# A change to a kernel

A Trainium2 kernel in raw Bass. Each change is traced through the code before it is run; then its result is given, and at the end why.

## The inputs

The reference program's inputs, by name, type and shape:

~~~text
x: float32 [4, 512, 512]
ctx_1024: float32 [4, 512, 256]
L0_attn_w_q: float32 [512, 512]
L0_attn_w_k: float32 [512, 512]
L0_attn_w_v: float32 [512, 512]
L0_attn_w_o: float32 [512, 512]
L0_xattn_in_proj_w: float32 [512, 256]
L0_xattn_conv_w: float32 [512, 4]
L0_xattn_conv_b: float32 [512]
L0_xattn_x_proj_w: float32 [48, 512]
L0_xattn_dt_proj_w: float32 [512, 16]
L0_xattn_dt_proj_b: float32 [512]
L0_xattn_A_log: float32 [512, 16]
L0_xattn_D: float32 [512]
L0_ffn_router_w: float32 [8, 512]
L0_ffn_w_gate: float32 [8, 352, 512]
L0_ffn_w_up: float32 [8, 352, 512]
L0_ffn_w_down: float32 [8, 512, 352]
~~~

## The kernel

This version passes the check below. Parts that the changes do not touch are left out, as marked.

~~~python
from contextlib import ExitStack
import concourse.bass as bass
from concourse import mybir
P = 128
NB, S, E = 4, 512, 512
KT = E // P
TOK = NB * S
TT = TOK // P
TB = S // P
HD, HG = 32, 4
NG = 4
NST = 16
# ... lines 13 to 17 left out
XR = 3 * NBC + DR
TURNS = NB * NG
NE, FI = 8, 352
FK = 3
# ... lines 22 to 27 stand in the diff
W_UP = 16.0
CHUNKS = 2 * NE
FRONT_DVE, JOIN_DVE = 27, 29
ALU = mybir.AluOpType
ACT = mybir.ActivationFunctionType
AX = mybir.AxisListType.X
F32 = mybir.dt.float32
BF16 = mybir.dt.bfloat16
I32 = mybir.dt.int32
U32 = mybir.dt.uint32
F16 = mybir.dt.float16
# ... lines 39 to 50 left out
class Chain:
    def __init__(self, eng, sem):
        self.eng, self.sem, self.done, self.at, self.n, self.per = eng, sem, 0, 0, 0, None
    def turn(self, i, per):
        self.at, self.n, self.per = i * per + self.done, 0, per
# ... lines 56 to 58 left out
        self.at = self.done
    def mark(self, ins):
        ins.then_inc(self.sem, 1)
        self.n += 1
        if self.per is None:
            self.done, self.at, self.n = self.done + 1, self.done + 1, 0
        return self.at + self.n
    def link(self, ins):
        self.eng.wait_ge(self.sem, self.mark(ins))
def apart(eng, steps):
    eng.sem_inc(steps, 1)
def decoder_layer(nc, x, ctx_t, w_attn_t, in_w_t, ssm_par, xp_t, dt_w_t, router_t, wg_t, wu_t, wd_t,
                  k_square, k_sel, k_shift, k_head, k_route, out):
    x_tok = x.rearrange("b (t p) c -> b p t c", p=P)
    with ExitStack() as ctx:
        base = (nc.sbuf_base + 63) // 64 * 64
        def at(name, offset, shape, dt):
            return nc.alloc_sbuf_tensor_at(name, shape, dt, offset=base + int(offset))
        def psum(name, shape, dt):
            return ctx.enter_context(nc.psum_tensor(name, shape, dt))
        def sem(name):
            return ctx.enter_context(nc.semaphore(name))
        o = 0
        def take(name, shape, dt, size):
            nonlocal o
            t = at(name, o, shape, dt)
            o += size
            return t
# ... lines 87 to 105 left out
        xqT = take("xqT", [P, KT, TOK], BF16, 16 * KB)
        scale_row = take("scale_row", [P, TOK], F32, 8 * KB)
        assert o <= 86 * KB, o
        f_junk = at("f_junk", 0, [P, KT, E], F32)
        f_xc = at("f_xc", 8 * KB, [P, TB, E], F32)
        f_xm = at("f_xm", 16 * KB, [P, TB, E], F32)
        f_xq = at("f_xq", 24 * KB, [P, TB, E], BF16)
# ... lines 113 to 117 left out
        w_stage = at("w_stage", 88 * KB, [P, 4, KT, E], F32)
        in_w = at("in_w", 126 * KB, [P, KC, E], F32)
        h = at("h", 124 * KB, [P, NH, S], F32)
        xp_w = at("xp_w", 130 * KB, [P, NG, XR], F32)
# ... lines 122 to 128 stand in the diff
        j_q = at("j_q", 136 * KB, [P, TB, E], BF16)
        j_qT = at("j_qT", 140 * KB, [P, KT, S], BF16)
        j_m = at("j_m", 144 * KB, [P, 2, E], F32)
        j_g = at("j_g", 144 * KB, [P, E], F32)
        xa = at("xa", 152 * KB, [P, TT, E], F32)
# ... lines 134 to 158 left out
        clip = take("clip", [P, TB], F32, 32)
# ... lines 160 to 162 left out
        mhl = take("mhl", [P, TB, 2 * HG], BF16, 64)
        rden = take("rden", [P, HG, TB], F32, 64)
        nm2 = take("nm2", [P, TT], F32, 64)
        rs2 = take("rs2", [P, TT], F32, 64)
# ... lines 167 to 172 stand in the diff
        j_n = at("j_n", 199 * KB, [P, 2, E], F32)
        j_nT = at("j_nT", 203 * KB, [P, 2, E], F32)
        c_sq = at("c_sq", 84 * KB, [P, 4, P], F32)
        c_shift = at("c_shift", 199 * KB, [P, HG, P], F32)
# ... lines 177 to 194 stand in the diff
        pr = take("pr", [P, TT, NE], F32, 512)
        m16 = take("m16", [P, TT], F32, 64)
        z16 = take("z16", [P, TT], F32, 64)
        top8 = take("top8", [P, TT, 8], F32, 512)
        ix8 = take("ix8", [P, TT, 8], U32, 512)
        ixf = take("ixf", [P, 2, TT], F32, 128)
# ... lines 201 to 210 left out
        cmp = take("cmp", [P, TILES, NE], F32, 1280)
        tef = take("tef", [P, TILES], F32, 192)
        c_route = take("c_route", [P, TT * NE + NE * TT + TILES * NE], F32, 2304)
        assert o <= 146 * KB, o / KB
        iota_e = c_route[:, 0:TT * NE].rearrange("p (t e) -> p t e", e=NE)
        keep_c = c_route[:, TT * NE:2 * TT * NE].rearrange("p (e t) -> p e t", t=TT)
        tile_no = c_route[:, 2 * TT * NE:].rearrange("p (j e) -> p j e", e=NE)
        bank = [psum(f"bank{i}", [P, 512], F32) for i in range(8)]
# ... lines 219 to 227 stand in the diff
        d_zero, d_route = sem("d_zero"), sem("d_route")
        consts, zeroed = sem("consts"), sem("zeroed")
        wabs_done, wsum_done, wt_done = sem("wabs_done"), sem("wsum_done"), sem("wt_done")
        dve_steps, act_steps, pool_steps = sem("dve_steps"), sem("act_steps"), sem("pool_steps")
        dve_own, act_own, pool_own = sem("dve_own"), sem("act_own"), sem("pool_own")
        f_stats, f_rstd, f_centred, f_quant, f_tr, f_trev, f_diag, f_row, f_rowev = map(
            sem, ("f_stats", "f_rstd", "f_centred", "f_quant", "f_tr", "f_trev", "f_diag", "f_row", "f_rowev"))
        f_in, f_inev, f_conv, f_silu, f_xd, f_xdev, f_tap = map(
            sem, ("f_in", "f_inev", "f_conv", "f_silu", "f_xd", "f_xdev", "f_tap"))
        d_rows = [sem(f"d_rows{b}") for b in range(NB)]
        d_B = [sem(f"d_B{s}") for s in range(NBB)]
        d_C = [sem(f"d_C{s}") for s in range(NCC)]
        dt_ps, dt_abs, dt_exp, dt_u1, dt_ln, dt_relu, dt_done, du_done = map(
            sem, ("dt_ps", "dt_abs", "dt_exp", "dt_u1", "dt_ln", "dt_relu", "dt_done", "du_done"))
        dA_done, dBu_pool, dBu_dve, dup_done, scan_done, hC_done, y_acc, y_ev, Du_done = map(
            sem, ("dA_done", "dBu_pool", "dBu_dve", "dup_done", "scan_done", "hC_done", "y_acc",
                  "y_ev", "Du_done"))
        q_ps, q_ev, k_ps, k_ev, v_ps, v_ev, s_ps, max_done, mhl_done, mT_ps, mT_ev = map(
            sem, ("q_ps", "q_ev", "k_ps", "k_ev", "v_ps", "v_ev", "s_ps", "max_done", "mhl_done",
                  "mT_ps", "mT_ev"))
        q16_done, k16_done, qz_done = sem("q16_done"), sem("k16_done"), sem("qz_done")
        st_ps, exp_done, pv_done, o_ev, dtw_ev = map(sem, ("st_ps", "exp_done", "pv_done", "o_ev", "dtw_ev"))
        main_done = sem("main_done")
        d_jx, j_used, j_quant, j_tr, j_trev, j_proj, j_x1, j_stats, j_rstd, j_silu, j_zt, j_gate = map(
            sem, ("d_jx", "j_used", "j_quant", "j_tr", "j_trev", "j_proj", "j_x1", "j_stats", "j_rstd",
                  "j_silu", "j_zt", "j_gate"))
        j_stats2, j_rstd2, j_nm2, j_norm, j_nt, j_ntev, j_lg, j_lgev = map(
            sem, ("j_stats2", "j_rstd2", "j_nm2", "j_norm", "j_nt", "j_ntev", "j_lg", "j_lgev"))
        r_c, r_exp, r_mask, r_rank, r_slots, r_norm = map(
            sem, ("r_c", "r_exp", "r_mask", "r_rank", "r_slots", "r_norm"))
        sc_done = [sem(f"sc_done{i}") for i in range(4)]
        d_wg, d_wu, d_wd = sem("d_wg"), sem("d_wu"), sem("d_wd")
        d_ex = [sem("d_ex0"), sem("d_ex1")]
        d_ey = [sem("d_ey0"), sem("d_ey1")]
        hi_done, w_split, e_hi = sem("hi_done"), sem("w_split"), sem("e_hi")
# ... lines 263 to 269 stand in the diff
            before, n = n // NST, n % NST
            if n in DVE_DBU:
                eng.wait_ge(dBu_dve, it * NDV + (before + 1) * NDV + DVE_DBU.index(n) + 1)
            else:
# ... lines 274 to 280 left out
        def _(sp):
            def load_w(w):
                sp.dma_start(w_stage[:, w], w_attn_t[w].rearrange("(k p) o -> p k o", p=P)).then_inc(d_w[w], 16)
            def load_x(b):
                sp.dma_start(xa[:, b * TB:(b + 1) * TB], x_tok[b]).then_inc(d_x[b], 16)
# ... lines 286 to 288 left out
            sp.dma_start(c_sq[:], k_square.rearrange("k p c -> p k c")).then_inc(d_const, 16)
# ... lines 290 to 296 left out
            sp.dma_start(xp_w[:], xp_t.rearrange("(g p) c -> p g c", p=P)).then_inc(d_ssm, 16)
            sp.dma_start(rw[:], router_t.rearrange("(k p) e -> p k e", p=P)).then_inc(d_const, 16)
            for w in range(1, 4):
                load_w(w)
# ... lines 301 to 309 stand in the diff
                sp.dma_start(Cs[n % NCC][:], bc_rows[NST + n:NST + n + 1, bass.ds(b * S, S)].broadcast_to([P, S])).then_inc(d_C[n % NCC], 16)
            for b in range(NB):
                sp.wait_ge(f_xdev, b + 2)
                sp.dma_start(bc_rows[:, b * S:(b + 1) * S], xd[0:NBC, b * S:(b + 1) * S]).then_inc(d_rows[b], 16)
# ... lines 314 to 320 left out
            sp.wait_ge(f_silu, NB * NG + 2)
# ... lines 322 to 335 left out
            def load_wd(experts):
                for e in experts:
                    sp.dma_start(wd[:, e, 0:FK - 1], wd_t[e, 0:(FK - 1) * P].rearrange("(f p) o -> p f o", p=P)).then_inc(d_wd, 16)
                    sp.dma_start(wd[0:FL, e, FK - 1], wd_t[e, (FK - 1) * P:FI]).then_inc(d_wd, 16)
            for b in range(NB):
# ... lines 341 to 343 left out
                half = slice(b % 2 * NE // 2, (b % 2 + 1) * NE // 2)
                for e in range(half.start, half.stop):
# ... lines 346 to 354 left out
            for c in range(4):
                sp.wait_ge(sc_done[c], 8 * TT)
            slots_xt = slots_x.rearrange("(t p) c -> t p c", p=P)
# ... lines 358 to 372 stand in the diff
            pool.sem_inc(hC_done, NCC)
            pool.sem_inc(dBu_pool, NPL)
            def deviation(b):
# ... lines 376 to 380 left out
            def softplus_end(nx, par_, i, part):
                if part == 0:
                    pool.wait_ge(dt_u1, i)
                    own.link(nc.gpsimd.tensor_tensor(sp_ab[:], sp_u1[:], sp_one[:, 0:1].broadcast_to([P, S]), ALU.subtract))
                elif part == 1:
                    own.link(nc.gpsimd.tensor_tensor(sp_ex[:], sp_ex[:], sp_ab[:], ALU.subtract))
                elif part == 2:
                    pool.wait_ge(dt_relu, i)
                    own.link(nc.gpsimd.tensor_tensor(sp_ab[:], sp_ex[:], du[:, par_], ALU.add))
                elif part == 3:
                    pool.wait_ge(dt_ln, i)
                    own.link(nc.gpsimd.tensor_tensor(delta[:, par_], delta[:, par_], sp_ab[:], ALU.add))
                    pool.sem_inc(dt_done, 1)
                else:
                    nc.gpsimd.tensor_tensor(du[:, par_], delta[:, par_], uy[:, nx], ALU.mult).then_inc(du_done, 1)
# ... lines 396 to 399 left out
            def drive(it, n, c):
                wait_B(pool, it, n)
                pool.wait_ge(scan_done, it * NST + n - NDB + 1 + NDB)
                nc.gpsimd.tensor_tensor(dBu[:, n % NDB], du[:, c], Bs[n % NBB][:], ALU.mult).then_inc(dBu_pool, 1)
            def times_C(it, n):
# ... lines 405 to 407 left out
                nc.gpsimd.tensor_tensor(hC[:, n % NHC], h[:, n % NH], Cs[n % NCC][:], ALU.mult).then_inc(hC_done, 1)
# ... lines 409 to 430 left out
            pool.sem_inc(main_done, 1)
# ... lines 432 to 434 left out
            def rstd_2(b):
                pool.wait_ge(j_stats2, b + 1)
                nc.gpsimd.tensor_tensor(rs2[:, bass.ts(b, TB)], vare[:], halfs[:], ALU.pow).then_inc(j_rstd2, 1)
# ... lines 438 to 442 left out
            pool.wait_ge(r_slots, 1)
            pool.wait_ge(d_zero, 16)
            for t in range(TT):
                pool.wait_ge(r_norm, t + 1)
                for j in range(2):
# ... lines 448 to 462 stand in the diff
            for free, count in ((exp_done, 1), (y_ev, 1), (f_trev, 2), (f_rowev, 1), (f_inev, 2),
                                (f_xdev, 1), (f_silu, 2), (j_trev, 2), (j_ntev, 2), (d_ey[0], 16),
                                (d_ey[1], 16)):
                act.sem_inc(free, count)
            def magnitudes(w):
                act.wait_ge(d_w[w], 16)
                own.link(nc.scalar.activation(f_junk[:], w_stage[:, w], ACT.Abs, accum_out=wstat[:, 0, w:w + 1]))
                act.sem_inc(wabs_done, 1)
            magnitudes(0)
            def take_in(b, g):
                act.wait_ge(f_in, b * NG + g + 1)
                nc.scalar.activation(f_xp[:, g, DC - 1:], bank[3 + g % 2][:], ACT.Copy).then_inc(f_inev, 1)
            def first_tap(b, g):
                act.wait_ge(f_inev, b * NG + g + 3)
                act.wait_ge(f_silu, b * NG + g + 1)
                nc.scalar.activation(f_cv[:, g % 2], f_xp[:, g, 0:S], ACT.Identity, bias=par[:, g, DC:DC + 1],
                                     scale=par[:, g, 0:1]).then_inc(f_tap, 1)
            def silu_u(b, g):
                act.wait_ge(f_conv, b * NG + g + 1)
                nc.scalar.activation(uy[:, b * NG + g], f_cv[:, g % 2], ACT.Silu).then_inc(f_silu, 1)
            def take_xd(b):
                act.wait_ge(f_xd, b + 1)
                nc.scalar.activation(xd[:, bass.ts(b, S)], bank[5][0:XR, :], ACT.Copy).then_inc(f_xdev, 1)
            def front(b, before):
# ... lines 487 to 491 left out
                for t in range(TB):
                    nc.scalar.activation(f_xc[:, t], xa[:, b * TB + t], ACT.Identity,
                                         bias=nmean[:, t:t + 1]).then_inc(f_centred, 1)
# ... lines 495 to 506 left out
                for t in range(TB):
                    act.wait_ge(f_tr, b * TB + t + 1)
                    nc.scalar.activation(xqT[:, :, bass.ds(b * S + t * P, P)],
                                         bank[t % 2].bitcast(BF16)[:, 0:E].rearrange("p (k c) -> p k c", k=KT),
                                         ACT.Copy).then_inc(f_trev, 1)
# ... lines 512 to 514 left out
                nc.scalar.activation(scale_row[:, bass.ts(b, S)], bank[2][:], ACT.Copy).then_inc(f_rowev, 1)
# ... lines 516 to 521 left out
            def softplus_mid(g, i, to, part):
                if part == 0:
                    act.wait_ge(dt_ps, i)
                    nc.scalar.activation(du[:, to], ps_misc[:], ACT.Relu, bias=par[:, g, dtb:dtb + 1]).then_inc(dt_relu, 1)
                    nc.scalar.activation(sp_ab[:], ps_misc[:], ACT.Abs, bias=par[:, g, dtb:dtb + 1]).then_inc(dt_abs, 1)
# ... lines 527 to 529 left out
                elif part == 2:
                    act.wait_ge(dt_exp, i)
                    nc.scalar.activation(sp_u1[:], sp_ex[:], ACT.Copy, bias=1.0).then_inc(dt_u1, 1)
# ... lines 533 to 535 left out
            act.wait_ge(f_silu, NB * NG + 2)
# ... lines 537 to 542 left out
            act.wait_ge(d_zero, 16)
# ... lines 544 to 548 left out
            act.wait_ge(f_xdev, NB + 1)
            nc.scalar.activation(ps_du[:], du[:, 0], ACT.Copy).then_inc(dup_done, 1)
            with act.Fori(0, TURNS) as it:
                b, g = it // NG, it % NG
                for n in range(NST):
# ... lines 554 to 560 left out
                    if n == 0:
# ... lines 562 to 567 left out
                        nc.scalar.activation(q16[:], qf[:], ACT.Copy).then_inc(q16_done, 1)
                        act.wait_ge(k_ev, it + 1)
                        apart(act, act_steps)
                        nc.scalar.activation(k16[:], kf[:], ACT.Copy).then_inc(k16_done, 1)
# ... lines 572 to 577 left out
                    if n == 1:
                        nc.scalar.activation(dt_wc[:], dt_w[:, bass.ds((it + 1) % NG * P, P)], ACT.Copy).then_inc(dtw_ev, 1)
                    for hh in QZ_STEP.get(n, []):
                        nc.scalar.activation(qz[hh % 2][:], qf[:], ACT.Copy, scale=headm[:, hh:hh + 1]).then_inc(qz_done, 1)
                    if n == MT_STEP:
                        act.wait_ge(mT_ps, it + 1)
                        nc.scalar.activation(mT[0:2 * HG], ps_misc.bitcast(BF16)[0:2 * HG, 0:S], ACT.Copy).then_inc(mT_ev, 1)
# ... lines 585 to 597 left out
                nc.scalar.activation(ps_du[:], du[:, (it + 1) % 2], ACT.Copy).then_inc(dup_done, 1)
                act.wait_ge(y_acc, it * NST + NST + NHC)
                apart(act, act_steps)
                nc.scalar.activation(uy[:, it], ps_y[:], ACT.Copy).then_inc(y_ev, 1)
            act.wait_ge(y_ev, TURNS + 1)
            act.sem_inc(main_done, 1)
            def rows_back(b, t):
                act.wait_ge(j_tr, b * TB + t + 1)
                nc.scalar.activation(j_qT[:, :, t * P:(t + 1) * P],
                                     bank[t % 2].bitcast(BF16)[:, 0:E].rearrange("p (k c) -> p k c", k=KT),
                                     ACT.Copy).then_inc(j_trev, 1)
# ... lines 609 to 611 left out
            def norm(b):
                act.wait_ge(j_nm2, b * 2 + 2)
                def norm_back(t):
                    act.wait_ge(j_nt, b * TB + t + 3)
                    nc.scalar.activation(j_nT[:, t % 2], bank[5 + t % 2][:], ACT.Copy).then_inc(j_ntev, 1)
                for t in range(TB):
                    act.wait_ge(j_nt, b * TB + t + 1)
                    nc.scalar.activation(j_n[:, t % 2], xa[:, b * TB + t], ACT.Identity,
                                         bias=nm2[:, bass.ds(b * TB + t, 1)],
                                         scale=rs2[:, bass.ds(b * TB + t, 1)]).then_inc(j_norm, 1)
# ... lines 622 to 634 left out
            def high_part(c):
# ... lines 636 to 640 left out
                nc.scalar.activation(w_hi[:, c % 2], w[:, c % NE], ACT.Copy, scale=W_UP).then_inc(hi_done, 1)
# ... lines 642 to 649 left out
            high_part(3)
            act.wait_ge(r_c, 1)
            nc.scalar.activation(pr[:], pr[:], ACT.Exp).then_inc(r_exp, 1)
            act.wait_ge(r_slots, 1)
# ... lines 654 to 664 stand in the diff
                nc.scalar.activation(e_xT[:, c, 0], bank[0][:], ACT.Copy).then_inc(e_hi, 1)
            def silu(j, c):
# ... lines 667 to 675 stand in the diff
            with act.Fori(0, TILES // 2 - 1) as i:
                for c in range(2):
# ... lines 678 to 693 stand in the diff
            for free, count in ((y_acc, NHC), (pv_done, NPT), (j_zt, 1), (j_nt, 2), (e_tr, 2),
                                (e_g, 2), (e_at, 2), (e_d, 2)):
                pe.sem_inc(free, count)
            pe.wait_ge(consts, 3)
# ... lines 698 to 707 left out
            def project_xd(b):
                pe.wait_ge(f_silu, b * NG + NG + 2)
                pe.wait_ge(f_xdev, b + 1)
# ... lines 711 to 739 left out
            pe.wait_ge(f_xdev, NB + 1)
# ... lines 741 to 842 left out
            pe.sem_inc(main_done, 1)
            def rows_t(b):
                for t in range(TB):
                    pe.wait_ge(j_quant, b * TB + t + 1)
                    pe.wait_ge(j_trev, b * TB + t + 1)
# ... lines 848 to 851 left out
            def project(b):
                for t in range(TB):
                    pe.wait_ge(j_trev, b * TB + t + 3)
# ... lines 855 to 867 left out
            def route(b):
                def logits(t):
                    pe.wait_ge(j_ntev, b * TB + t + 3)
# ... lines 871 to 874 left out
                for t in range(TB):
                    pe.wait_ge(j_norm, b * TB + t + 1)
                    pe.wait_ge(j_ntev, b * TB + t + 1)
# ... lines 878 to 900 left out
            pe.wait_ge(r_slots, 1)
            def expert(j):
                return pe.value_load(tile_e[0:1, bass.ds(j, 1)], min_val=0, max_val=NE - 1)
            def rows_t(j, c, half):
                pe.wait_ge(d_ex[c], half * 16 + 16)
# ... lines 906 to 926 left out
            def down(j, c, e):
                pe.wait_ge(e_atev, j + 2)
                pe.wait_ge(e_dev, j + 1)
# ... lines 930 to 938 left out
            with pe.Fori(0, TILES // 2 - 1) as i:
# ... lines 940 to 946 left out
            rows_t(LAST, 0, LAST // 2)
            for j in (LAST - 1, LAST):
# ... lines 949 to 951 left out
            act_t(LAST, 0)
            down(LAST, 0, expert(LAST))
        @block.vector
        def _(dve):
            own = Chain(dve, dve_own)
            v = nc.vector
            for free, count in ((scan_done, NDB), (dBu_dve, NDV), (o_ev, 2), (j_x1, 2), (j_gate, 1), (j_used, 1),
                                (j_lgev, 1), (e_trev, 1), (e_act, 2), (e_atev, 1), (e_dev, 2)):
# ... lines 960 to 965 stand in the diff
            v.tensor_copy(maskK[:], c_sq[:, 2])
            v.tensor_copy(triB[:], c_sq[:, 3])
            v.tensor_copy(shift[:], c_shift[:]).then_inc(consts, 1)
            def ternary(ws, sums, w_0):
                r = slice(w_0, w_0 + ws)
                own.link(v.tensor_scalar(wstat[:, 1, r], sums, 1.0 / (E * E), 1e-5, ALU.mult, ALU.max))
                own.link(v.reciprocal(wstat[:, 2, r], wstat[:, 1, r]))
                for w in range(w_0, w_0 + ws):
                    own.link(v.tensor_scalar(w_stage[:, w], w_stage[:, w], wstat[:, 2, w:w + 1], 1.0, ALU.mult, ALU.min))
                    own.link(v.tensor_scalar(w_stage[:, w], w_stage[:, w], -1.0, ROUND, ALU.max, ALU.add))
                    v.tensor_scalar(wT[:, w], w_stage[:, w], ROUND, None, ALU.subtract).then_inc(wt_done, 1)
            def stats_x(b):
                for t in range(TB):
                    own.mark(v.bn_stats(bn6[:, t], xa[:, b * TB + t]))
                dve.wait_ge(dve_own, own.at + own.n)
                apart(dve, dve_steps)
                for t in range(TB):
                    own.mark(v.bn_aggr(mv[:, t], bn6[:, t]))
                dve.wait_ge(dve_own, own.at + own.n)
                own.mark(v.tensor_scalar(nmean[:], mv[:, :, 0], -1.0, None, ALU.mult))
                v.tensor_scalar(vare[:], mv[:, :, 1], EPS, None, ALU.add).then_inc(f_stats, 1)
            def quantise_x(b):
                dve.wait_ge(f_centred, b * TB + TB)
                own.link(v.tensor_reduce(amax[:], f_xc[:], AX, ALU.max, apply_absolute_value=True))
                dve.wait_ge(f_rstd, b + 1)
                own.link(v.tensor_tensor(clip[:], amax[:], rstd[:], ALU.mult))
                own.link(v.tensor_scalar(clip[:], clip[:], 1e-5, None, ALU.max))
                own.mark(v.tensor_scalar(dq[:, bass.ts(b, TB)], clip[:], 1.0 / 127, None, ALU.mult))
                own.link(v.reciprocal(tmp4[:], clip[:]))
                own.link(v.scalar_tensor_tensor(out=qs[:], in0=tmp4[:], scalar=127.0, in1=rstd[:], op0=ALU.mult, op1=ALU.mult))
# ... lines 996 to 1001 left out
            def convolve(b, g):
                dve.wait_ge(f_tap, b * NG + g + 1)
                for j in range(1, DC):
                    ins = v.scalar_tensor_tensor(out=f_cv[:, g % 2], in0=f_xp[:, g, j:j + S], scalar=par[:, g, j:j + 1],
# ... lines 1006 to 1032 left out
            dve.wait_ge(f_silu, NB * NG + 2)
            v.memset(mT[:], 0.0)
            v.memset(vf[:, :, :, HD:], 1.0).then_inc(vf_ones, 1)
            with dve.Fori(0, TURNS) as it:
                own.turn(it, 1 + HG)
                b, g = it // NG, it % NG
                def drive(n):
# ... lines 1040 to 1042 left out
                    v.tensor_tensor(dBu[:, n % NDB], ps_du[:], Bs[n % NBB][:], ALU.mult).then_inc(dBu_dve, 1)
                def head_out(hh):
# ... lines 1045 to 1047 left out
                    v.tensor_tensor(xa[:, bass.ts(b, TB), bass.ds(g * P + hh * HD, HD)], po[:, :, 0:HD],
                                    rden[:, hh, :, None].broadcast_to([P, TB, HD]), ALU.mult).then_inc(o_ev, 1)
                for n in range(NST):
# ... lines 1051 to 1055 left out
                    v.tensor_tensor_scan(h[:, n % NH], ps_dA[n % NDA][:], dBu[:, n % NDB], 0.0,
                                         ALU.mult, ALU.add).then_inc(scan_done, 1)
                    if n == 0:
                        dve.wait_ge(q_ps, it + 1)
                        v.scalar_tensor_tensor(out=qf[:], in0=ps_misc[:], scalar=cqk[:, 0:1],
                                               in1=scale_row[:, bass.ts(b, S)], op0=ALU.mult, op1=ALU.mult).then_inc(q_ev, 1)
                        dve.wait_ge(k_ps, it + 1)
                        v.tensor_tensor(kf[:], ps_k[:], scale_row[:, bass.ts(b, S)], ALU.mult).then_inc(k_ev, 1)
                    for m in MAX_STEP[n]:
                        hh, qt = m // TB, m % TB
                        dve.wait_ge(s_ps, it * 16 + m + 1)
                        v.tensor_reduce(mx[:, qt, hh:hh + 1], ps_max[m % 3][:, 0:(qt + 1) * P], AX, ALU.max).then_inc(max_done, 1)
# ... lines 1068 to 1076 left out
            dve.sem_inc(main_done, 1)
            def stats(b, done):
# ... lines 1079 to 1086 left out
                v.tensor_scalar(vare[:], mv[:, :, 1], EPS, None, ALU.add).then_inc(done, 1)
# ... lines 1088 to 1096 left out
            def residual(b, tiles):
                if 0 in tiles:
                    dve.wait_ge(d_jx, b * 16 + 16)
                for t in tiles:
                    dve.wait_ge(j_proj, b * TB + t + 1)
                    v.scalar_tensor_tensor(out=xa[:, b * TB + t], in0=bank[2 + t % 2][:], scalar=tmp4[:, t:t + 1],
                                           in1=j_x[:, t], op0=ALU.mult, op1=ALU.add).then_inc(j_x1, 1)
            def residual_stats(b):
                dve.wait_ge(j_x1, b * TB + TB + 2)
                dve.sem_inc(j_used, 1)
                stats(b, j_stats)
            def gate_mean(b):
                dve.wait_ge(j_rstd, b + 1)
                apart(dve, dve_steps)
                v.scalar_tensor_tensor(out=nmean[:], in0=mv[:, :, 0], scalar=-1.0, in1=rstd[:], op0=ALU.mult,
                                       op1=ALU.mult).then_inc(j_nm2, 1)
            def gated(b, quantised):
# ... lines 1114 to 1116 left out
                for t in range(TB):
                    dve.wait_ge(j_zt, b * TB + t + 2)
                    v.tensor_tensor(j_g[:], ps_z[t % 3][:], uy[:, b * TB + t], ALU.mult).then_inc(j_gate, 1)
# ... lines 1120 to 1123 left out
            def router_mean(b):
                dve.wait_ge(j_rstd2, b + 1)
                apart(dve, dve_steps)
                v.scalar_tensor_tensor(out=nm2[:, bass.ts(b, TB)], in0=mv[:, :, 0], scalar=-1.0,
                                       in1=rs2[:, bass.ts(b, TB)], op0=ALU.mult, op1=ALU.mult).then_inc(j_nm2, 1)
            def take_logits(b):
                dve.wait_ge(j_lg, b + 1)
                apart(dve, dve_steps)
                v.tensor_copy(lg[:, bass.ts(b, TB)], bank[7][:, 0:TB * NE].rearrange("p (t e) -> p t e", e=NE)).then_inc(j_lgev, 1)
# ... lines 1133 to 1168 left out
            for t in range(TT):
                own.mark(v.max(top8[:, t], pr[:, t]))
            dve.wait_ge(dve_own, own.at)
            for t in range(TT):
                own.mark(v.max_index(ix8[:, t], top8[:, t], pr[:, t]))
            dve.wait_ge(dve_own, own.at)
            own.link(v.tensor_tensor(z16[:], top8[:, :, 0], top8[:, :, 1], ALU.add))
            own.link(v.tensor_scalar(z16[:], z16[:], 1e-20, None, ALU.add))
            own.link(v.reciprocal(m16[:], z16[:]))
            for j in range(2):
                own.mark(v.tensor_tensor(w12[:, j], top8[:, :, j], m16[:], ALU.mult))
                own.link(v.tensor_copy(ixf[:, j], ix8[:, :, j]))
                own.link(v.tensor_tensor(oh[:, j], iota_e, over_e(ixf[:, j]), ALU.is_equal))
            v.tensor_tensor(ohB[:], oh[:, 0], oh[:, 1], ALU.add).then_inc(r_mask, 1)
            dve.wait_ge(r_rank, 1)
            own.link(v.tensor_copy(cnt[:], bank[1][:, 0:TT * NE].rearrange("p (t e) -> p e t", e=NE)))
            own.link(v.tensor_tensor_scan(incl[:].rearrange("p e t -> p (e t)"), c_route[:, TT * NE:2 * TT * NE],
                                          cnt[:].rearrange("p e t -> p (e t)"), 0.0, ALU.mult, ALU.add))
            own.mark(v.tensor_tensor(cnt[:], incl[:], cnt[:], ALU.subtract))
            own.mark(v.memset(ones8[:], 1.0))
            own.link(v.tensor_scalar(nt[:, 0], incl[:, :, TT - 1], 1.0 / P, 127.0 / 256, ALU.mult, ALU.add))
            own.link(v.tensor_scalar(nt[:, 1], nt[:, 0], ROUND, None, ALU.add))
            own.link(v.tensor_scalar(nt[:, 0], nt[:, 1], ROUND, None, ALU.subtract))
            own.link(v.tensor_tensor_scan(nt[:, 2], ones8[:], nt[:, 0], 0.0, ALU.mult, ALU.add))
            own.link(v.tensor_tensor(nt[:, 3], nt[:, 2], nt[:, 0], ALU.subtract))
            own.link(v.tensor_scalar(nt[:, 3], nt[:, 3], float(P), None, ALU.mult))
            own.link(v.tensor_tensor(smat[:], bank[0][:, 0:TT * NE].rearrange("p (t e) -> p t e", e=NE),
                                     cnt[:].rearrange("p e t -> p t e"), ALU.add))
            own.link(v.tensor_tensor(smat[:], smat[:], nt[:, 3:4].broadcast_to([P, TT, NE]), ALU.add))
            for j in range(2):
                own.link(v.tensor_tensor(sx[:], smat[:], oh[:, j], ALU.mult))
                own.link(v.tensor_reduce(slf[:, j], sx[:], AX, ALU.add))
# ... lines 1201 to 1207 stand in the diff
                dve.wait_ge(e_hi, j + 1)
                v.tensor_tensor(e_xT[:, c, 1], bank[0][:], e_xT[:, c, 0], ALU.subtract).then_inc(e_trev, 1)
            def act(j, c):
                dve.wait_ge(e_silu, j + 1)
                dve.wait_ge(e_at, j + 1)
                v.scalar_tensor_tensor(out=e_a[:, c], in0=bank[3 + c][:, 0:FI], scalar=1 / W_UP, in1=e_s[:, c],
                                       op0=ALU.mult, op1=ALU.mult).then_inc(e_act, 1)
            def act_back(j, c):
                dve.wait_ge(e_at, j + 3)
                dve.wait_ge(e_d, j + 1)
                v.tensor_copy(e_aT[:, c, 0:FK - 1], bank[5][:, 0:(FK - 1) * P].rearrange("p (f c) -> p f c", c=P))
                v.tensor_copy(e_aT[0:FL, c, FK - 1], bank[5][0:FL, (FK - 1) * P:FK * P]).then_inc(e_atev, 1)
            def rows_out(j, c, half):
                dve.wait_ge(e_d, j + 3)
                dve.wait_ge(d_ey[c], half * 16 + 16)
                v.tensor_copy(e_y[:, c], bank[6 + c][:]).then_inc(e_dev, 1)
            for c in range(4):
                dve.wait_ge(sc_done[c], 8 * TT)
            low_part(0, 0)
            low_part(1, 1)
            act(0, 0)
            with dve.Fori(0, TILES // 2 - 1) as i:
                for c in range(2):
                    j = i * 2 + c + 1
                    low_part(j + 1, c)
                    act_back(j - 1, c)
                    act(j, 1 - c)
                    rows_out(j - 1, c, i)
            low_part(LAST, 0)
            for j in (LAST - 1, LAST):
                act_back(j - 1, (j - 1) % 2)
                act(j, j % 2)
                rows_out(j - 1, (j - 1) % 2, (j - 1) // 2)
# ... lines 1241 to 1253 stand in the diff
    import numpy as np
    import concourse.bacc as bacc
    from concourse.bass_utils import run_bass_kernel_spmd
    f = np.float32
# ... lines 1258 to 1262 left out
    a["ssm_par"] = np.concatenate([
        np.asarray(L0_xattn_conv_w), np.asarray(L0_xattn_conv_b)[:, None], np.asarray(L0_xattn_dt_proj_b)[:, None],
        np.asarray(L0_xattn_D)[:, None], np.asarray(L0_xattn_A_log)], axis=1)
    xp = np.asarray(L0_xattn_x_proj_w)
    a["xp_t"] = np.concatenate([xp[DR:], xp[DR:], xp[DR:], xp[:DR]]).T
    a["dt_w_t"] = np.concatenate([np.zeros((3 * NBC, E), f), np.asarray(L0_xattn_dt_proj_w).T])
# ... lines 1269 to 1276 left out
    sh = np.zeros((P, HG, P), f)
# ... lines 1278 to 1280 left out
    a["k_head"] = np.repeat(np.eye(HG, dtype=f), HD, axis=0)
    keep = np.ones((NE, TT), f)
    keep[:, 0] = 0
    row = np.concatenate([np.tile(np.arange(NE, dtype=f), TT), keep.ravel(), np.repeat(np.arange(TILES, dtype=f), NE)])
# ... lines 1285 to 1293 left out
~~~

## The check

Each version is built for the chip and then run in the instruction-level simulator with its race detector on. The run must end, and the outputs must be finite and agree with the reference within bounds. A version can fail by a data race, a semaphore race, a deadlock, NaN or inf, wrong values, a read of memory that it has not written, or a refusal by the build. The simulator fills memory that was never written with NaN and refuses most reads of bytes that still belong to an earlier tile.

## Change 1, to the kernel above

~~~diff
--- before.py
+++ after.py
@@ -22,6 +22,7 @@
 FL = FI - 2 * P
 TILES = (2 * TOK) // P + NE - 1
 LAST = TILES - 1
+EW = E + 2
 EPS = 1e-5
 ROUND = 1.5 * 2.0**23
 KB = 1024
@@ -122,7 +123,7 @@
         dt_w = at("dt_w", 134 * KB, [XR, E], F32)
         Du = sp_u1
         qz = [at("qz0", 86 * KB, [P, S], F32), at("qz1", 132 * KB, [P, S], F32)]
-        zeros = at("zeros", 132 * KB, [P, E], F32)
+        zeros = at("zeros", 131.75 * KB, [P, EW], F32)
         j_z = at("j_z", 120 * KB, [P, TB, E], F32)
         j_x = at("j_x", 128 * KB, [P, TB, E], F32)
         wT = at("wT", 136 * KB, [P, 4, KT, E], BF16)
@@ -167,6 +168,7 @@
         w12 = take("w12", [P, 2, TT], F32, 128)
         slot = take("slot", [P, 2, TT], I32, 128)
         tile_e = take("tile_e", [P, TILES], I32, 192)
+        pad_p = take("pad_p", [P, 1], F32, 32)
         rw = take("rw", [P, KT, NE], F32, 128)
         assert o <= 198 * KB + 256, o / KB
         xd = at("xd", 199 * KB, [XR, TOK], F32)
@@ -177,18 +179,22 @@
         wg = at("wg", 0, [P, NE, KT, FI], F32)
         wu = at("wu", 44 * KB, [P, NE, KT, FI], F32)
         wd = at("wd", 88 * KB, [P, NE, FK, E], F32)
-        e_x = at("e_x", 136 * KB, [P, 2, E], F32)
+        e_x = at("e_x", 136 * KB, [P, 2, EW], F32)
         wg16 = at("wg16", 0, [P, NE, KT, FI, 2], F16)
         wu16 = at("wu16", 44 * KB, [P, NE, KT, FI, 2], F16)
         w_hi = at("w_hi", 146 * KB, [P, 2, KT, FI], F16)
-        e_xT = at("e_xT", 140 * KB, [P, 2, 2, E], F16)
-        e_s = at("e_s", 144 * KB, [P, 2, FI], F32)
+        e_xT = at("e_xT", 140 * KB + 64, [P, 2, 2, E], F16)
+        e_s = at("e_s", 144 * KB + 64, [P, 2, FI], F32)
         e_a = at("e_a", 147 * KB, [P, 2, FI], F32)
         e_aT = at("e_aT", 199 * KB, [P, 2, FK, P], F32)
-        e_y = at("e_y", 203 * KB, [P, 2, E], F32)
-        o_r = at("o_r", 0, [P, 4, 2, E], F32)
-        o_o = at("o_o", 20 * KB, [P, 4, E], F32)
-        j_n4 = at("j_n4", 199 * KB, [P, 4, E], F32)
+        e_y = at("e_y", 202 * KB, [P, 2, E], F32)
+        o_r = at("o_r", 0, [P, TT, 2 * E], F32)
+        o_o = at("o_o", 64 * KB, [P, TT, E], F32)
+        j_n4 = at("j_n4", 198 * KB + 768, [P, 4, EW], F32)
+        meta = at("meta", 206 * KB + 832, [P, TT, 2], F32)
+        same = at("same", 206 * KB + 960, [P, TILES], F32)
+        ids = at("ids", 207 * KB + 128, [P, TILES], I32)
+        tile_f = at("tile_f", 207 * KB + 320, [P, TILES], F32)
         ro = 136 * KB
         lg = at("lg", 198 * KB + 256, [P, TT, NE], F32)
         o = ro
@@ -219,9 +225,9 @@
         ps_misc, ps_sc, ps_o, ps_y, ps_du, ps_dA = bank[0], bank[1:3], [bank[0], bank[3]], bank[4], bank[5], bank[6:8]
         ps_k, ps_v, ps_max = bank[1], bank[2], bank[1:4]
         ps_z = bank[4:7]
-        slots_x = nc.dram_tensor("slots_x", (TILES * P, E), F32, kind="Internal").ap()
+        slots_x = nc.dram_tensor("slots_x", (TILES * P, EW), F32, kind="Internal").ap()
         bc_rows = nc.dram_tensor("bc_rows", (NBC, TOK), F32, kind="Internal").ap()
-        slots_y = nc.dram_tensor("slots_y", (TILES * P, E), F32, kind="Internal").ap()
+        pair_y = nc.dram_tensor("pair_y", (2 * TOK + P, E), F32, kind="Internal").ap()
         d_const, d_ssm, d_ctx = sem("d_const"), sem("d_ssm"), [sem("d_ctx0"), sem("d_ctx1")]
         d_w = [sem(f"d_w{i}") for i in range(4)]
         d_x = [sem(f"d_x{i}") for i in range(NB)]
@@ -263,7 +269,8 @@
         e_tr, e_trev, e_g, e_silu, e_act, e_at, e_atev, e_d, e_dev = map(
             sem, ("e_tr", "e_trev", "e_g", "e_silu", "e_act", "e_at", "e_atev", "e_d", "e_dev"))
         vf_ones = sem("vf_ones")
-        g_row = [sem(f"g_row{i}") for i in range(4)]
+        g_row = [sem(f"g_row{i}") for i in range(TT // 4)]
+        id_done = sem("id_done")
         o_done = sem("o_done")
         d_out = [sem(f"d_out{i}") for i in range(4)]
         def wait_dBu(eng, it, n):
@@ -301,9 +308,9 @@
             for b in range(1, NB):
                 load_x(b)
                 load_ctx(b)
-            sp.wait_ge(zeroed, 1)
+            sp.wait_ge(zeroed, 2)
             sp.dma_start(slots_x.rearrange("(t p) c -> p t c", p=P),
-                         zeros[:, None, :].broadcast_to([P, TILES, E])).then_inc(d_zero, 16)
+                         zeros[:, None, :].broadcast_to([P, TILES, EW])).then_inc(d_zero, 16)
             def load_B(n, b):
                 sp.dma_start(Bs[n % NBB][:], bc_rows[n:n + 1, bass.ds(b * S, S)].broadcast_to([P, S])).then_inc(d_B[n % NBB], 16)
             def load_C(n, b):
@@ -358,15 +365,21 @@
             with sp.Fori(0, TILES // 2) as i:
                 for c in range(2):
                     sp.wait_ge(e_tr, i * 2 + c + 1)
+                    sp.wait_ge(id_done, i * 2 + c + 1)
                     sp.dma_start(e_x[:, c], slots_xt[i * 2 + c]).then_inc(d_ex[c], 16)
             sp.wait_ge(e_tr, LAST + 1)
+            sp.wait_ge(id_done, LAST + 1)
             sp.dma_start(e_x[:, 0], slots_xt[LAST]).then_inc(d_ex[0], 16)
+            for c in range(2):
+                sp.wait_ge(d_ey[c], 16 * ((TILES + 1 - c) // 2) + 16)
+            for t in range(TT):
+                sp.dma_start(o_r[:, t], pair_y[t * 2 * P:(t + 1) * 2 * P].rearrange("(p j) c -> p (j c)", j=2)).then_inc(g_row[t // 4], 16)
             for c in range(4):
                 sp.wait_ge(d_out[c], 16 * (TT // 4))
         @block.gpsimd
         def _(pool):
             own = Chain(pool, pool_own)
-            nc.gpsimd.memset(zeros[:], 0.0).then_inc(zeroed, 1)
+            nc.gpsimd.memset(zeros[:, 0:E], 0.0).then_inc(zeroed, 1)
             nc.gpsimd.memset(onesF[:], 1.0).then_inc(consts, 1)
             nc.gpsimd.memset(onesB[:], 1.0).then_inc(consts, 1)
             own.link(nc.gpsimd.memset(halfs[:], -0.5))
@@ -448,15 +461,22 @@
                     pool.indirect_dma_start(
                         out=slots_x, out_offset=bass.IndirectOffsetOnAxis(ap=slot[:, j, t:t + 1], axis=0),
                         in_=j_n4[:, t % 4], in_offset=None).then_inc(sc_done[t % 4], 16)
-            for c in range(2):
-                pool.wait_ge(d_ey[c], 16 * ((TILES + 1 - c) // 2) + 16)
-            for t in range(TT):
-                if t >= 4:
-                    pool.wait_ge(o_done, t - 3)
-                for j in range(2):
-                    pool.indirect_dma_start(
-                        out=o_r[:, t % 4, j], out_offset=None, in_=slots_y,
-                        in_offset=bass.IndirectOffsetOnAxis(ap=slot[:, j, t:t + 1], axis=0)).then_inc(g_row[t % 4], 16)
+            def row_ids(j):
+                pool.wait_ge(d_ex[j % 2], j // 2 * 16 + 16)
+                own.link(nc.gpsimd.tensor_tensor(same[:, j:j + 1], e_x[:, j % 2, E + 1:EW], tile_f[:, j:j + 1], ALU.is_equal))
+                nc.gpsimd.tensor_tensor(ids[:, j:j + 1], e_x[:, j % 2, E:E + 1], same[:, j:j + 1], ALU.add).then_inc(id_done, 1)
+            def rows_home(j):
+                pool.wait_ge(id_done, j + 3)
+                pool.wait_ge(e_dev, j + 3)
+                pool.indirect_dma_start(out=pair_y, out_offset=bass.IndirectOffsetOnAxis(ap=ids[:, j:j + 1], axis=0),
+                                        in_=e_y[:, j % 2], in_offset=None).then_inc(d_ey[j % 2], 16)
+            pool.sem_inc(id_done, 2)
+            row_ids(0)
+            row_ids(1)
+            for j in range(TILES):
+                if j + 2 < TILES:
+                    row_ids(j + 2)
+                rows_home(j)
         @block.scalar
         def _(act):
             own = Chain(act, act_own)
@@ -654,11 +674,11 @@
             for t in range(TT):
                 if t >= 4:
                     act.wait_ge(sc_done[t % 4], 32 * (t // 4))
-                nc.scalar.activation(j_n4[:, t % 4], xa[:, t], ACT.Identity, bias=nm2[:, t:t + 1],
+                nc.scalar.activation(j_n4[:, t % 4, E:EW], meta[:, t], ACT.Copy)
+                nc.scalar.activation(j_n4[:, t % 4, 0:E], xa[:, t], ACT.Identity, bias=nm2[:, t:t + 1],
                                      scale=rs2[:, t:t + 1]).then_inc(r_norm, 1)
                 if 4 <= t + 1 < CHUNKS:
                     high_part(t + 1)
-            slots_yt = slots_y.rearrange("(t p) c -> t p c", p=P)
             def transposed(j, c):
                 act.wait_ge(e_tr, j + 3)
                 act.wait_ge(e_g, j + 1)
@@ -667,9 +687,6 @@
                 act.wait_ge(e_g, j + 3)
                 act.wait_ge(e_act, j + 1)
                 nc.scalar.activation(e_s[:, c], bank[1 + c][:, 0:FI], ACT.Silu, scale=1 / W_UP).then_inc(e_silu, 1)
-            def store(j, c):
-                act.wait_ge(e_dev, j + 3)
-                act.dma_start(slots_yt[j], e_y[:, c]).then_inc(d_ey[c], 16)
             transposed(0, 0)
             transposed(1, 1)
             silu(0, 0)
@@ -678,16 +695,12 @@
                     j = i * 2 + c + 1
                     transposed(j + 1, c)
                     silu(j, 1 - c)
-                    store(j - 1, c)
             transposed(LAST, 0)
             silu(LAST - 1, 1)
-            store(LAST - 2, 0)
             silu(LAST, 0)
-            store(LAST - 1, 1)
-            store(LAST, 0)
             for t in range(TT):
                 act.wait_ge(o_done, t + 1)
-                act.dma_start(out[t * P:(t + 1) * P, :], o_o[:, t % 4]).then_inc(d_out[t % 4], 16)
+                act.dma_start(out[t * P:(t + 1) * P, :], o_o[:, t]).then_inc(d_out[t % 4], 16)
         @block.tensor
         def _(pe):
             mm = nc.tensor.matmul
@@ -960,6 +973,10 @@
                 dve.sem_inc(free, count)
             own.link(v.memset(f_xp[:, :, 0:DC - 1], 0.0))
             dve.wait_ge(d_const, 64)
+            own.link(v.tensor_reduce(clip[:, 0:1], c_sq[:, 3], AX, ALU.add))
+            own.link(v.tensor_scalar(zeros[:, E:E + 1], clip[:, 0:1], float(2 * TOK), None, ALU.add))
+            own.link(v.tensor_scalar(pad_p[:], clip[:, 0:1], -2.0, 2.0 * P - 2, ALU.mult, ALU.add))
+            v.memset(zeros[:, E + 1:EW], -1.0).then_inc(zeroed, 1)
             v.tensor_copy(identF[:], c_sq[:, 0])
             v.tensor_copy(identB[:], c_sq[:, 0])
             v.tensor_copy(maskQ[:], c_sq[:, 1])
@@ -1201,7 +1218,10 @@
             own.mark(v.tensor_copy(slot[:], slf[:]))
             own.link(v.tensor_tensor(cmp[:], tile_no, nt[:, 2:3].broadcast_to([P, TILES, NE]), ALU.is_ge))
             own.link(v.tensor_reduce(tef[:], cmp[:], AX, ALU.add))
-            v.tensor_scalar(tile_e[:], tef[:], float(NE - 1), None, ALU.min).then_inc(r_slots, 1)
+            own.link(v.tensor_scalar(tile_f[:], tef[:], float(NE - 1), None, ALU.min))
+            own.mark(v.tensor_copy(meta[:, :, 1], ixf[:, 1]))
+            own.link(v.tensor_scalar(meta[:, :, 0], tile_no[:, 0:TT, 0], 2.0 * P, pad_p[:, 0:1], ALU.mult, ALU.add))
+            v.tensor_copy(tile_e[:], tile_f[:]).then_inc(r_slots, 1)
             for c in range(2, CHUNKS):
                 split_weights(c)
             def low_part(j, c):
@@ -1241,13 +1261,11 @@
             act_back(LAST, 0)
             rows_out(LAST, 0, LAST // 2)
             for t in range(TT):
-                dve.wait_ge(g_row[t % 4], 32 * (t // 4 + 1))
-                if t >= 4:
-                    dve.wait_ge(d_out[t % 4], 16 * (t // 4))
-                own.link(v.scalar_tensor_tensor(out=o_o[:, t % 4], in0=o_r[:, t % 4, 0], scalar=w12[:, 0, t:t + 1],
+                dve.wait_ge(g_row[t // 4], 64)
+                own.link(v.scalar_tensor_tensor(out=o_o[:, t], in0=o_r[:, t, 0:E], scalar=w12[:, 0, t:t + 1],
                                                 in1=xa[:, t], op0=ALU.mult, op1=ALU.add))
-                v.scalar_tensor_tensor(out=o_o[:, t % 4], in0=o_r[:, t % 4, 1], scalar=w12[:, 1, t:t + 1],
-                                       in1=o_o[:, t % 4], op0=ALU.mult, op1=ALU.add).then_inc(o_done, 1)
+                v.scalar_tensor_tensor(out=o_o[:, t], in0=o_r[:, t, E:2 * E], scalar=w12[:, 1, t:t + 1],
+                                       in1=o_o[:, t], op0=ALU.mult, op1=ALU.add).then_inc(o_done, 1)
 def kernel(x, ctx_1024, L0_attn_w_q, L0_attn_w_k, L0_attn_w_v, L0_attn_w_o, L0_xattn_in_proj_w, L0_xattn_conv_w,
            L0_xattn_conv_b, L0_xattn_x_proj_w, L0_xattn_dt_proj_w, L0_xattn_dt_proj_b, L0_xattn_A_log, L0_xattn_D,
            L0_ffn_router_w, L0_ffn_w_gate, L0_ffn_w_up, L0_ffn_w_down):
~~~

### Trace

1. Hunks in order.
 - `EW = 514`; `zeros` moves to 131.75 KB and is `EW` wide.
 - `pad_p` is taken.
 - `e_x`, `e_xT`, `e_s`, `e_y`, `o_r`, `o_o` and `j_n4` move or grow; `meta`, `same`, `ids` and `tile_f` are new.
 - `slots_x` widens; `slots_y` becomes `pair_y` of `2 * TOK + P` rows.
 - `g_row` is indexed by t//4; `id_done` is new.
 - SP: `zeroed` 2, an `id_done` wait per load, and plain loads of `o_r`.
 - Pool: zeros only columns 0..511, builds row ids, and scatters `e_y` instead of gathering.
 - ACT: copies `meta` and loses `store`. DVE: pad columns, `pad_p`, `tile_f`, `meta`, and a final sum from the new layouts.

2. Early SBUF. `zeros` spans 134912 to 136968 bytes, below `dt_w` at 134 KB = 137216. Does it cut into `xp_w` at 130 KB? That holds 4·XR·4 bytes. `XR = 3 * NBC + DR`, whose terms are not all printed. `in_w` at 126 KB with `xp_w` at 130 KB suggests KC = 2, and rank 16 would give XR = 112, 1792 bytes, ending exactly at 131.75 KB. The line is left out, so no finding. `qz1` overlaps as before, and ACT's `act.wait_ge(d_zero, 16)` precedes the main loop that writes it.

3. Late SBUF.
 - `lg` ends at 198 KB+768. `j_n4` takes 8224 bytes to 206 KB+800. `meta` runs from +832 to +960. `same` is 39·4 = 156 bytes, to 207 KB+92. `ids` ends at 207 KB+284 and `tile_f` at 207 KB+476 = 212444 bytes. Against 208 KB = 212992 that leaves 548 bytes for `base`, whose value is not printed.
 - `e_x` ends at 140 KB+16, `e_xT` runs from 140 KB+64 to 144 KB+64, and `e_s` ends at 146 KB+832, under `e_a` at 147 KB.
 - `e_aT` ends at 202 KB where `e_y` starts; `e_y` ends at 206 KB.
 - `pad_p` adds 32 bytes under an assert whose other terms are partly left out.

4. Who last used the reused bytes? `meta` and `same` lie over `j_nT`, read by the logits matmuls; DVE's `take_logits` waits `j_lg` before any routing, so those reads are over. `e_aT` and `e_y` lie over `j_n4`; DVE waits `sc_done[c] >= 8 * TT` = 128, which is 4 tiles · 2 scatters · 16. Closed.

5. Pad columns. `dve.wait_ge(d_const, 64)` precedes the read of `c_sq[:, 3]`. The reduce is linked, so `clip` has landed before both tensor_scalars. Pool writes columns 0..511 and DVE 512 and 513; SP waits `zeroed` at 2, which needs both. Since `smat` uses the product of `triB` as an exclusive rank, row p of a strict upper triangle sums to 127-p. Then pad_p = -2(127-p)+254 = 2p, and column E of a pad row is 4096+127-p, between 4096 and 4223. `pair_y` has 4224 rows, so the index is in bounds.

6. Real ids. `meta[:, t, 0]` = 256t+2p = 2·token and `meta[:, t, 1]` = the second expert. Pool's `same` is 1 when that expert equals `tile_f[j]`, so ids = 2·token or 2·token+1. The load `"(p j) c -> p (j c)"` with j=2 puts the first choice in 0:E and the second in E:2E, matching `w12[:, 0]` and `w12[:, 1]`. Pads carry -1, so `same` is 0. All 4096 real rows get written before being read.

7. ACT's `meta` copy has no increment of its own; the following activation carries `r_norm`. The Trainium skill's PSUM page calls ScalarE's queue strict FIFO, and both instructions run on that engine, with Pool waiting for the later one. `meta` itself is complete because DVE links it before `r_slots`, which ACT awaits.

8. Semaphore counts. `id_done` starts at 2; row_ids(j) brings it to j+3.
 - SP's load j needs j+1, i.e. row_ids(j-2), so `e_x` is not overwritten early. Load 0 needs 1; load 20 needs 21; load 38 needs 39, from row_ids(36).
 - row_ids(38) needs `d_ex[0]` at 320, and twenty even loads give it.
 - rows_home(j) needs `e_dev` at j+3, from rows_out(j).
 - rows_out(j) needs rows_home(j-2).
 - The final SP waits are 336 and 320: twenty and nineteen scatters plus 16.

9. Deadlock? Pool runs row_ids(j+2) before rows_home(j). It needs load j+2, which needs `e_tr` j+3 (PE transpose j) and row_ids(j). Neither needs rows_home(j). For j = 37 and 38 no row_ids remains. No cycle in the printed lines. Whether Pool's `Chain` has left its loop mode is in lines left out.

10. Tail. `o_r` fills 0 to 64 KB over the weights, after both `d_ey` waits, which follow every down product. `o_o` fills 64 to 96 KB after `g_row` reaches 64 = four loads. `o_o` tiles no longer rotate, so the dropped `d_out` wait guards nothing.

11. What orders two scatters to `pair_y`? rows_home(j) and rows_home(j+1) use different `d_ey`. Before scatter 37, Pool waits `id_done` 40 and `e_dev` 40; the latter is rows_out(37), which awaits `d_ey[1]` for scatter 35. Nothing waits for scatter 36. Sharing the Pool queue is no help: the DMA page says two DMAs on one engine or queue are not ordered, and the completion semaphore is the ordering available.

12. Do neighbours write the same rows? Real ids are unique. Pad ids are 4096+127-p in every tile, with no term in j. The pair count 4096 fills 32 tiles plus whole-tile rounding over eight experts, between 0 and 7, typically 3 or 4. Around 36 of 39 tiles are then used, and tiles 36, 37 and 38 are all pad. Scatter 36 and scatter 37 both write all of rows 4096 to 4223. Even with one empty tile, it would collide with expert 7's last partial tile on that tile's pad partitions. Only a routing with hardly any such neighbours escapes.

13. Is it harmless? The values are zeros and SP loads only rows below 4096, so no output changes. Yet these are two unordered DRAM writes to the same bytes. The old `store` wrote `slots_yt[j]`, a separate block per tile, so this sharing is new. The `slots_x` scatters write distinct slots.

14. Weighing. Counts, ids, layouts and the tail hold on the printed lines; `base`, XR and the `pad_p` assert are unseen. The fault followed to its end is the shared pad rows of `pair_y`, unordered between tiles j and j+1 on nearly any routing. A detector following the actual rows of an indirect write should report it; one that treats a single queue as ordered would let it through, and then the values agree. The forecast is a data race on `pair_y`, with real doubt about whether it is reported.

Verdict before the run: it fails with a data race (chance of passing: 42 in 100).

### Result

The version was refused by the build.

~~~text
AssertionError: tensor_tensor on nc.gpsimd: is_equal with in0 dt.float32, in1 dt.float32 and out dt.float32 has no Pool-engine datapath: with a floating-point out the Pool engine runs only pow, or add, subtract and mult on floating-point inputs (neuron-cc: NCC_IBIR766 "the Pool engine only supports pow/add/subtract/mult for float TensorTensor", or NCC_IXCG966 / NCC_IXCG083 when in0 is a 32- or 64-bit integer); use nc.vector.tensor_tensor
  line 1309, in kernel: decoder_layer(nc, **args, out=out)
  line 379, in decoder_layer: @block.gpsimd
  line 474, in _: row_ids(0)
  line 466, in row_ids: own.link(nc.gpsimd.tensor_tensor(same[:, j:j + 1], e_x[:, j % 2, E + 1:EW], tile_f[:, j:j + 1], ALU.is_equal))
~~~

## Trying a fix

The message refuses `row_ids(0)`: `nc.gpsimd.tensor_tensor` is given `ALU.is_equal` with in0, in1 and out all float32, and for a floating-point out Pool has only pow, add, subtract and mult. The three operands are column E + 1 of `e_x`, `tile_f` and `same`, all declared F32. Change 1 set this off by placing the expert comparison on Pool. A repair can form 2·token plus the equality on another engine that can compare, after load j and before scatter j. `low_part(j, c)` on DVE is such a place: its `e_hi` wait follows the PE transpose, which waited for `d_ex`. One `scalar_tensor_tensor` does both operations, so no linked pair is needed inside the `Fori`. The second Pool instruction, a float add into I32, moves too. The two initial `id_done` counts move to DVE, so that one engine makes all its increments.

~~~diff
--- before.py
+++ after.py
@@ -193,5 +193,4 @@
         j_n4 = at("j_n4", 198 * KB + 768, [P, 4, EW], F32)
         meta = at("meta", 206 * KB + 832, [P, TT, 2], F32)
-        same = at("same", 206 * KB + 960, [P, TILES], F32)
         ids = at("ids", 207 * KB + 128, [P, TILES], I32)
         tile_f = at("tile_f", 207 * KB + 320, [P, TILES], F32)
@@ -462,8 +461,4 @@
                         out=slots_x, out_offset=bass.IndirectOffsetOnAxis(ap=slot[:, j, t:t + 1], axis=0),
                         in_=j_n4[:, t % 4], in_offset=None).then_inc(sc_done[t % 4], 16)
-            def row_ids(j):
-                pool.wait_ge(d_ex[j % 2], j // 2 * 16 + 16)
-                own.link(nc.gpsimd.tensor_tensor(same[:, j:j + 1], e_x[:, j % 2, E + 1:EW], tile_f[:, j:j + 1], ALU.is_equal))
-                nc.gpsimd.tensor_tensor(ids[:, j:j + 1], e_x[:, j % 2, E:E + 1], same[:, j:j + 1], ALU.add).then_inc(id_done, 1)
             def rows_home(j):
                 pool.wait_ge(id_done, j + 3)
@@ -471,10 +466,5 @@
                 pool.indirect_dma_start(out=pair_y, out_offset=bass.IndirectOffsetOnAxis(ap=ids[:, j:j + 1], axis=0),
                                         in_=e_y[:, j % 2], in_offset=None).then_inc(d_ey[j % 2], 16)
-            pool.sem_inc(id_done, 2)
-            row_ids(0)
-            row_ids(1)
             for j in range(TILES):
-                if j + 2 < TILES:
-                    row_ids(j + 2)
                 rows_home(j)
         @block.scalar
@@ -970,5 +960,5 @@
             v = nc.vector
             for free, count in ((scan_done, NDB), (dBu_dve, NDV), (o_ev, 2), (j_x1, 2), (j_gate, 1), (j_used, 1),
-                                (j_lgev, 1), (e_trev, 1), (e_act, 2), (e_atev, 1), (e_dev, 2)):
+                                (j_lgev, 1), (e_trev, 1), (e_act, 2), (e_atev, 1), (e_dev, 2), (id_done, 2)):
                 dve.sem_inc(free, count)
             own.link(v.memset(f_xp[:, :, 0:DC - 1], 0.0))
@@ -1228,4 +1218,7 @@
                 dve.wait_ge(e_hi, j + 1)
                 v.tensor_tensor(e_xT[:, c, 1], bank[0][:], e_xT[:, c, 0], ALU.subtract).then_inc(e_trev, 1)
+                v.scalar_tensor_tensor(out=ids[:, bass.ds(j, 1)], in0=tile_f[:, bass.ds(j, 1)],
+                                       scalar=e_x[:, c, E + 1:EW], in1=e_x[:, c, E:E + 1],
+                                       op0=ALU.is_equal, op1=ALU.add).then_inc(id_done, 1)
             def act(j, c):
                 dve.wait_ge(e_silu, j + 1)
~~~

No Pool comparison remains. `low_part` runs for tiles 0 to 38 once each, so `id_done` still reaches j + 3, and load j needs only `low_part(j - 2)`, which closes no cycle. The new risks are the loop-indexed one-column operands and the ordering of `e_x` through PE and ACT. The larger doubt was hidden by the refusal: neighbouring scatters share the pad rows of `pair_y` without a completion wait, as steps 11 to 13 found, and may now be reported. Chance of passing: 45 in 100.

The patched version stopped with an error in the simulator.

~~~text
RuntimeError: Attempt to update semaphore #229 d_ey0 in software dma but it must start at 0 and instead its value is 16
~~~

### A second try, on top of the first

The run shows that the first fault is gone: the build accepts the version, and another fault that the refusal hid now shows. The message says that a software DMA found `d_ey0` at 16 where it must start at 0. The 16 comes from the ACT list of free counts, `(d_ey[0], 16)`. It suited the old `store`, issued from ACT; change 1 made the first DMA on `d_ey` an indirect scatter from Pool. `d_ey[1]` has the same slip. A repair drops both initial counts and takes 16 off both kinds of wait: DVE's in `rows_out`, where half·16 counts the earlier scatters of that slot, and SP's final ones, now 320 and 304. Steps 11 and 12 also found adjacent scatters writing the same pad rows unordered, so `rows_home` now waits for the previous scatter's full count.

~~~diff
--- before.py
+++ after.py
@@ -371,5 +371,5 @@
             sp.dma_start(e_x[:, 0], slots_xt[LAST]).then_inc(d_ex[0], 16)
             for c in range(2):
-                sp.wait_ge(d_ey[c], 16 * ((TILES + 1 - c) // 2) + 16)
+                sp.wait_ge(d_ey[c], 16 * ((TILES + 1 - c) // 2))
             for t in range(TT):
                 sp.dma_start(o_r[:, t], pair_y[t * 2 * P:(t + 1) * 2 * P].rearrange("(p j) c -> p (j c)", j=2)).then_inc(g_row[t // 4], 16)
@@ -464,4 +464,6 @@
                 pool.wait_ge(id_done, j + 3)
                 pool.wait_ge(e_dev, j + 3)
+                if j > 0:
+                    pool.wait_ge(d_ey[(j - 1) % 2], 16 * ((j - 1) // 2 + 1))
                 pool.indirect_dma_start(out=pair_y, out_offset=bass.IndirectOffsetOnAxis(ap=ids[:, j:j + 1], axis=0),
                                         in_=e_y[:, j % 2], in_offset=None).then_inc(d_ey[j % 2], 16)
@@ -472,6 +474,5 @@
             own = Chain(act, act_own)
             for free, count in ((exp_done, 1), (y_ev, 1), (f_trev, 2), (f_rowev, 1), (f_inev, 2),
-                                (f_xdev, 1), (f_silu, 2), (j_trev, 2), (j_ntev, 2), (d_ey[0], 16),
-                                (d_ey[1], 16)):
+                                (f_xdev, 1), (f_silu, 2), (j_trev, 2), (j_ntev, 2)):
                 act.sem_inc(free, count)
             def magnitudes(w):
@@ -1233,5 +1234,5 @@
             def rows_out(j, c, half):
                 dve.wait_ge(e_d, j + 3)
-                dve.wait_ge(d_ey[c], half * 16 + 16)
+                dve.wait_ge(d_ey[c], half * 16)
                 v.tensor_copy(e_y[:, c], bank[6 + c][:]).then_inc(e_dev, 1)
             for c in range(4):
~~~

Both `d_ey` semaphores are now 0 when the first scatter uses them. `rows_out(j)` waits for exactly the scatters of its slot up to j - 2, and a wait for 0 passes for the first two tiles. Pool's new wait names a scatter already issued, so it closes no cycle, and it orders the shared pad rows. What remains in doubt is the tail, the values of the ids and the early extents of `zeros` beside lines left out. Chance of passing: 76 in 100.

The patched version passed the check.

The run confirms both `d_ey` counts and the comparison on DVE; the patched version was not run on a chip. The patch cures the faults reported. Pool's extra wait orders the shared pad rows but gives up the overlap of adjacent scatters where their rows differ; no run tested it alone, so its need is not proven.

## Why change 1 failed

The first rule comes from the build's message: what Pool may run depends on the operation together with the dtypes of its operands. Before the change no printed Pool instruction compared floats; the `is_equal` for `oh` stood on DVE.

The refusal hid a second fault. A semaphore that counts software DMAs has to be 0 at its first DMA use; the simulator enforces this, and the Trainium skill's page "DMA: Bandwidth & Descriptors" asks it of the semaphore of any DMA. Before the change the first DMA on each `d_ey` was `act.dma_start` in `store`, a hardware-generated one, so the free count of 16 passed the check. The scatter in `rows_home` is issued from Pool and is a software DMA. Since the semaphore cannot be raised beforehand, a buffer's first free turn can be expressed by a lower threshold in the waits, as the patch does.

On a chip. The build refuses this version, so no program exists and nothing reaches a chip.

The trace in hindsight. Steps 6 and 14 went wrong, and step 8 left a question unasked. Step 6 took "`same` is 1 when that expert equals `tile_f[j]`" as given, and step 14 passed the counts and the ids as sound and forecast a data race where the build refused the version. No step asked whether Pool may run the compare, although every other printed Pool `tensor_tensor` uses add, subtract, mult or pow.

Step 8's final waits of 336 and 320 add up, but the "plus 16" in them stands for the initial count that was the second fault. It needed a question about who issues the first DMA on `d_ey`, which the hunk that replaces `store` by an indirect scatter raises.

Step 11's fact holds: nothing printed orders scatters 36 and 37, and step 12 rightly finds pad ids without j. No run tested that overlap, since the patch that let the program go past its first scatter also ordered them. Step 12's "typically 3 or 4" extra tiles from rounding is an estimate, not a count from the code.

To carry over. When a change puts work on the Pool engine, check the instruction itself before tracing any ordering: an elementwise operation against its operand dtypes, since a `tensor_tensor` compare of floats with a floating-point output is refused there, and a DMA's completion semaphore for an initial count, since a software DMA's has to start at 0.
